# Grouped-query attention and gated feed-forward layer with two post layer norms

A Trainium2 kernel in Tile, and a series of changes to it. Each change is traced through the code, then its result is given.

For each of eight key groups the kernel takes 32 query positions of four heads at a time: TensorE forms the scores in a `pair` tile, VectorE masks and takes the maximum, ScalarE exponentiates into a `cp` piece, GpSimd scales it, and VectorE transposes 32×32 blocks into `x`. DMAs in `gather` reassemble `x` into `y`; a `Late` generator then multiplies `y` with the values and `wo` and adds into `res`, while an `Early` generator issues the next group's projections. Python counts matmul units in `run` to interleave scores, late and early work, and `keep_in_program_order` fixes that order on TensorE. `x` and `y` have one slot for each side (tiles 0 to 3, tiles 4 to 7), and `make_room` issues the readers of the older `y` before a tile's last scores. After the layer norm, gate and up products run as seven half-size products per block pair, followed by the down product and the second norm.

## The reference

~~~python
import numpy as np
import jax
import jax.numpy as jnp
def _softmax(x, axis=-1):
    return jax.nn.softmax(x, axis=axis)
def _gelu(x):
    return jax.nn.gelu(x, approximate=True)
def _silu(x):
    return jax.nn.silu(x)
def _sigmoid(x):
    return jax.nn.sigmoid(x)
def _layernorm(x, axis=-1, eps=1e-05):
    m = jnp.mean(x, axis=axis, keepdims=True)
    v = jnp.var(x, axis=axis, keepdims=True)
    return (x - m) / jnp.sqrt(v + eps)
def _scatter_add(tgt, idx, src, axis=0):
    return tgt.at[idx].add(src)
def _segment_sum(src, seg, n):
    return jax.ops.segment_sum(src, seg, n)
kernel_name = 'mk_seq_postln_d1_jaxref_r8_f17f9a'
def setup_inputs(seed: int=0):
    np.random.seed(seed)
    _w = jnp.asarray
    def _L0_attn_setup():
        import jax, jax.numpy as jnp
        import numpy as np
        H, KV, HD, HID = (32, 8, 128, 512)
        THETA, FACTOR, HI_FF, LO_FF, ORIG_MAX = (500000.0, 8.0, 4.0, 1.0, 1024)
        def _llama3_inv_freq():
            inv = 1.0 / THETA ** (np.arange(0, HD, 2, dtype=np.float64) / HD)
            wavelen = 2.0 * np.pi / inv
            low_wl = ORIG_MAX / LO_FF
            high_wl = ORIG_MAX / HI_FF
            smooth = (ORIG_MAX / wavelen - LO_FF) / (HI_FF - LO_FF)
            scaled = np.where(wavelen > low_wl, inv / FACTOR, inv)
            mid = (wavelen <= low_wl) & (wavelen >= high_wl)
            scaled = np.where(mid, (1 - smooth) * inv / FACTOR + smooth * inv, scaled)
            return scaled.astype(np.float32)
        def _rope_cos_sin(T):
            inv = _llama3_inv_freq()
            pos = np.arange(T, dtype=np.float32)
            freqs = pos[:, None] * inv[None, :]
            emb = np.concatenate([freqs, freqs], axis=-1)
            return (jnp.asarray(np.cos(emb)), jnp.asarray(np.sin(emb)))
        def _rotate_half(x):
            x1, x2 = jnp.split(x, 2, axis=-1)
            return jnp.concatenate([-x2, x1], axis=-1)
        key = jax.random.key(seed)
        ks = jax.random.split(key, 5)
        s = 1.0 / np.sqrt(HID)
        return {'x': jax.random.normal(ks[0], (1, 256, HID), jnp.float32), 'wq': jax.random.normal(ks[1], (HID, H * HD), jnp.float32) * s, 'wk': jax.random.normal(ks[2], (HID, KV * HD), jnp.float32) * s, 'wv': jax.random.normal(ks[3], (HID, KV * HD), jnp.float32) * s, 'wo': jax.random.normal(ks[4], (H * HD, HID), jnp.float32) * s}
    _L0_attn_in = _L0_attn_setup()
    def _L0_ffn_setup():
        import jax, jax.numpy as jnp
        import numpy as np
        RMS_EPS = 1e-05
        key = jax.random.key(seed)
        k1, k2, k3, k4 = jax.random.split(key, 4)
        B, S, H, I = (1, 256, 512, 1792)
        x = jax.random.normal(k1, (B, S, H), dtype=jnp.float32)
        ln_w = jnp.ones((H,), dtype=jnp.float32)
        gate_w = jax.random.normal(k2, (I, H), dtype=jnp.float32) * 0.02
        up_w = jax.random.normal(k3, (I, H), dtype=jnp.float32) * 0.02
        down_w = jax.random.normal(k4, (H, I), dtype=jnp.float32) * 0.02
        return {'x': x, 'ln_w': ln_w, 'gate_w': gate_w, 'up_w': up_w, 'down_w': down_w}
    _L0_ffn_in = _L0_ffn_setup()
    _d = {'L0_attn_x': _L0_attn_in['x'], 'L0_attn_wq': _L0_attn_in['wq'], 'L0_attn_wk': _L0_attn_in['wk'], 'L0_attn_wv': _L0_attn_in['wv'], 'L0_attn_wo': _L0_attn_in['wo'], 'L0_ffn_ln_w': _L0_ffn_in['ln_w'], 'L0_ffn_gate_w': _L0_ffn_in['gate_w'], 'L0_ffn_up_w': _L0_ffn_in['up_w'], 'L0_ffn_down_w': _L0_ffn_in['down_w']}
    _x0 = _d['L0_attn_x']
    _d['L0_attn_x'] = jax.random.normal(jax.random.fold_in(jax.random.key(seed), 1), (1, 1024, 512), dtype=_x0.dtype)
    del _x0
    return _d
def reference(L0_attn_x, L0_attn_wq, L0_attn_wk, L0_attn_wv, L0_attn_wo, L0_ffn_ln_w, L0_ffn_gate_w, L0_ffn_up_w, L0_ffn_down_w):
    def _L0_attn_ref(x, wq, wk, wv, wo):
        import jax, jax.numpy as jnp
        import numpy as np
        H, KV, HD, HID = (32, 8, 128, 512)
        THETA, FACTOR, HI_FF, LO_FF, ORIG_MAX = (500000.0, 8.0, 4.0, 1.0, 1024)
        def _llama3_inv_freq():
            inv = 1.0 / THETA ** (np.arange(0, HD, 2, dtype=np.float64) / HD)
            wavelen = 2.0 * np.pi / inv
            low_wl = ORIG_MAX / LO_FF
            high_wl = ORIG_MAX / HI_FF
            smooth = (ORIG_MAX / wavelen - LO_FF) / (HI_FF - LO_FF)
            scaled = np.where(wavelen > low_wl, inv / FACTOR, inv)
            mid = (wavelen <= low_wl) & (wavelen >= high_wl)
            scaled = np.where(mid, (1 - smooth) * inv / FACTOR + smooth * inv, scaled)
            return scaled.astype(np.float32)
        def _rope_cos_sin(T):
            inv = _llama3_inv_freq()
            pos = np.arange(T, dtype=np.float32)
            freqs = pos[:, None] * inv[None, :]
            emb = np.concatenate([freqs, freqs], axis=-1)
            return (jnp.asarray(np.cos(emb)), jnp.asarray(np.sin(emb)))
        def _rotate_half(x):
            x1, x2 = jnp.split(x, 2, axis=-1)
            return jnp.concatenate([-x2, x1], axis=-1)
        B, T, _ = x.shape
        q = (x @ wq).reshape(B, T, H, HD).transpose(0, 2, 1, 3)
        k = (x @ wk).reshape(B, T, KV, HD).transpose(0, 2, 1, 3)
        v = (x @ wv).reshape(B, T, KV, HD).transpose(0, 2, 1, 3)
        cos, sin = _rope_cos_sin(T)
        q = q * cos + _rotate_half(q) * sin
        k = k * cos + _rotate_half(k) * sin
        rep = H // KV
        k = jnp.repeat(k, rep, axis=1)
        v = jnp.repeat(v, rep, axis=1)
        scores = jnp.einsum('bhtd,bhsd->bhts', q, k) * (1.0 / np.sqrt(HD))
        mask = jnp.tril(jnp.ones((T, T), dtype=bool))
        scores = jnp.where(mask, scores, -jnp.inf)
        att = jax.nn.softmax(scores, axis=-1)
        out = jnp.einsum('bhts,bhsd->bhtd', att, v)
        out = out.transpose(0, 2, 1, 3).reshape(B, T, H * HD)
        return out @ wo
    def _L0_ffn_ref(x, ln_w, gate_w, up_w, down_w):
        import jax, jax.numpy as jnp
        import numpy as np
        RMS_EPS = 1e-05
        var = jnp.mean(jnp.square(x), axis=-1, keepdims=True)
        nx = x * jax.lax.rsqrt(var + RMS_EPS) * ln_w
        g = jnp.einsum('bsh,ih->bsi', nx, gate_w)
        u = jnp.einsum('bsh,ih->bsi', nx, up_w)
        return jnp.einsum('bsi,hi->bsh', jax.nn.silu(g) * u, down_w)
    x = L0_attn_x
    x = _layernorm(x + _L0_attn_ref(x, L0_attn_wq, L0_attn_wk, L0_attn_wv, L0_attn_wo), axis=-1)
    x = _layernorm(x + _L0_ffn_ref(x, L0_ffn_ln_w, L0_ffn_gate_w, L0_ffn_up_w, L0_ffn_down_w), axis=-1)
    return x
_drawn_inputs = setup_inputs
def setup_inputs(seed=0):
    import zlib
    import numpy as np
    out = dict(_drawn_inputs(seed))
    spreads = {'L0_ffn_ln_w': (1.0, 0.2)}
    factors = {}
    for name, (base, spread) in spreads.items():
        noise = np.random.default_rng([zlib.crc32(name.encode()), seed]).standard_normal(out[name].shape)
        drawn = base * np.exp(spread * noise) if base else spread * noise
        out[name] = jnp.asarray(drawn.astype(out[name].dtype))
    for name, factor in factors.items():
        out[name] = (out[name] * factor).astype(out[name].dtype)
    return out
~~~

## The kernel

This version passes the check below.

~~~python
import math
from collections import deque
from contextlib import ExitStack
import concourse.bass as bass
import concourse.tile as tile
from concourse import mybir
from concourse._compat import with_exitstack
from concourse.masks import make_identity
F32 = mybir.dt.float32
AF = mybir.ActivationFunctionType
ALU = mybir.AluOpType
AX = mybir.AxisListType
PSUM = bass.MemoryType.PSUM
P = 128
T = 1024
HID = 512
HEADS = 32
KV = 8
HD = 128
REP = HEADS // KV
INNER = 1792
NT = T // P
NC = HID // P
NI = INNER // P
W = 512
Q = 32
B = P // Q
VW = 2 * HD
EPS = 1e-5
MASKED = -3.0e38
ORDER = [7, 0, 6, 1, 5, 2, 4, 3]
ARRIVAL = 21
COPY = 3
HEAVY = 33 + 36 + 32
CARRIED = 16
AHEAD = 0
HELD = 6
KEPT = 8
MOST = 2.5
LEAST = 2
@with_exitstack
def kernel_body(
    ctx: ExitStack,
    tc: tile.TileContext,
    x: bass.AP,
    wq: bass.AP,
    wk: bass.AP,
    wv: bass.AP,
    wo: bass.AP,
    ln_w: bass.AP,
    gate_t: bass.AP,
    up_t: bass.AP,
    down_t: bass.AP,
    rope_cos: bass.AP,
    rope_sin: bass.AP,
    out: bass.AP,
):
    nc = tc.nc
    scale = 1.0 / math.sqrt(HD)
    def pool(name, bufs, **kw):
        return ctx.enter_context(tc.tile_pool(name=name, bufs=bufs, **kw))
    const = pool("const", 1)
    small = pool("small", 8)
    wide = pool("wide", 1)
    qp = pool("qp", 2)
    wp = pool("wp", 2)
    cp = pool("cp", 11)
    ps_s = pool("ps_s", 2, space=PSUM)
    ps_m = pool("ps_m", 4, space=PSUM)
    def matmul(*args, **kw):
        tc.keep_in_program_order(nc.tensor.matmul(*args, **kw))
    def turn(dst, src):
        tc.keep_in_program_order(nc.tensor.transpose(dst, src, ident))
    def pair(name):
        return ps_s.tile([P, 2 * W], F32, tag="pair", name=name)
    def mbank(name):
        return ps_m.tile([P, W], F32, tag="mbank", name=name)
    def stat(tag, name):
        return small.tile([P, 1], F32, tag=tag, name=name)
    def piece(name):
        return cp.tile([P, T], F32, tag="c", name=name)
    res = [const.tile([P, HID], F32, tag=f"res{i}", name=f"res{i}") for i in range(NT)]
    for i in range(NT):
        nc.sync.dma_start(res[i], x[i * P : (i + 1) * P, :])
    ident = const.tile([P, P], F32, tag="ident", name="ident")
    make_identity(nc, ident)
    mask = const.tile([P, Q], F32, tag="mask", name="mask")
    nc.gpsimd.memset(mask, 0.0)
    for h in range(REP):
        nc.gpsimd.affine_select(
            mask[h * Q : (h + 1) * Q, :],
            mask[h * Q : (h + 1) * Q, :],
            pattern=[[-1, Q]],
            base=0,
            channel_multiplier=1,
            compare_op=ALU.is_ge,
            fill=MASKED,
        )
    eps = const.tile([P, 2], F32, tag="eps", name="eps")
    nc.gpsimd.memset(eps[:, 0:1], EPS)
    nc.gpsimd.memset(eps[:, 1:2], EPS * EPS)
    lnw = const.tile([P, NC], F32, tag="lnw", name="lnw")
    mvs = const.tile([P, NT, 2], F32, tag="mvs", name="mvs")
    rs = const.tile([P, 2, NT], F32, tag="rs", name="rs")
    def statistics(i, mv, name):
        parts = small.tile([P, 6], F32, tag="bn", name=f"{name}_bn{i}")
        nc.vector.bn_stats(parts, res[i])
        nc.vector.bn_aggr(mv, parts)
    with ExitStack() as att:
        ap = att.enter_context(tc.tile_pool(name="ap", bufs=2))
        wqp = att.enter_context(tc.tile_pool(name="wqp", bufs=6))
        xy = att.enter_context(tc.tile_pool(name="xy", bufs=1))
        xT = wide.tile([P, NC, T], F32, tag="wide", name="xT")
        cos, sin = piece("cos"), piece("sin")
        wvs, wks, wqs, wos = {}, {}, {}, {}
        def load_wv(m):
            t = piece(f"wv{m}").rearrange("p (c f) -> p c f", c=NC)
            src = wv[:, m * VW : (m + 1) * VW]
            nc.sync.dma_start(t, src.rearrange("(c p) f -> p c f", p=P))
            wvs[m] = t
        def load_wk(g):
            t = ap.tile([P, NC, HD], F32, tag="wk", name=f"wk{g}")
            src = wk[:, g * HD : (g + 1) * HD]
            nc.sync.dma_start(t, src.rearrange("(c p) f -> p c f", p=P))
            nc.gpsimd.tensor_scalar(t, t, scale, 1.0, ALU.mult, ALU.mult)
            wks[g] = t
        def load_wq(n):
            if n >= HEADS:
                return
            t = wqp.tile([P, NC, HD], F32, tag="wq", name=f"wq{n}")
            src = wq[:, n * HD : (n + 1) * HD]
            nc.sync.dma_start(t, src.rearrange("(c p) f -> p c f", p=P))
            wqs[n] = t
        def load_wo(g):
            t = wp.tile([P, REP, HID], F32, tag="w", name=f"wo{g}")
            src = wo[g * REP * HD : (g + 1) * REP * HD, :]
            nc.sync.dma_start(t, src.rearrange("(c p) f -> p c f", p=P))
            wos[g] = t
        load_wk(0)
        load_wq(0)
        nc.sync.dma_start(cos, rope_cos)
        nc.sync.dma_start(sin, rope_sin)
        for n in range(1, 5):
            load_wq(n)
        load_wv(0)
        load_wk(1)
        load_wo(0)
        nc.sync.dma_start(lnw, ln_w.rearrange("(c p) -> p c", p=P))
        for i in range(NT):
            pt = mbank(f"xt_ps{i}").rearrange("p (c t) -> p c t", c=NC)
            for c in range(NC):
                turn(pt[:, c, :], res[i][:, c * P : (c + 1) * P])
            nc.vector.tensor_copy(xT[:, :, i * P : (i + 1) * P], pt)
        kTs, qTs, vs = {}, {}, {}
        def values(m, j):
            if j % 4 == 0:
                vs[m, j // 4] = piece(f"v{m}_{j // 4}").rearrange("p (j f) -> p j f", j=4)
            pv = mbank(f"v_ps{m}_{j}")[:, :VW]
            for c in range(NC):
                matmul(
                    pv,
                    lhsT=xT[:, c, j * P : (j + 1) * P],
                    rhs=wvs[m][:, c, :],
                    start=(c == 0),
                    stop=(c == NC - 1),
                )
                if c == NC - 1:
                    nc.scalar.copy(vs[m, j // 4][:, j % 4, :], pv)
                yield VW / W
        def project(dst, w, h, name):
            ts = slice(h * W, (h + 1) * W)
            ps = mbank(f"{name}_ps{h}")
            for c in range(NC):
                matmul(
                    ps,
                    lhsT=w[:, c, :],
                    rhs=xT[:, c, ts],
                    start=(c == 0),
                    stop=(c == NC - 1),
                )
                if c < NC - 1:
                    yield 1
            a = ap.tile([P, W], F32, tag="rope_a", name=f"{name}_a{h}")
            b = ap.tile([P, W], F32, tag="rope_b", name=f"{name}_b{h}")
            nc.vector.tensor_tensor(a, ps, cos[:, ts], ALU.mult)
            nc.vector.tensor_tensor(b[:64, :], ps[64:, :], sin[64:, ts], ALU.mult)
            nc.vector.tensor_tensor(b[64:, :], ps[:64, :], sin[:64, ts], ALU.mult)
            shape = "p (n q) -> p n q"
            if len(dst.shape) == 3:
                a, b = a.rearrange(shape, q=Q), b.rearrange(shape, q=Q)
            nc.gpsimd.tensor_tensor(dst, a, b, ALU.add)
            yield 1
        def project_keys(g, h):
            if h == 0:
                kTs[g] = piece(f"kT{g}")
            yield from project(kTs[g][:, h * W : (h + 1) * W], wks[g], h, f"k{g}")
        def project_queries(g, head, h):
            if head == 0 and h == 1:
                qTs[g] = qp.tile([P, T // Q, REP, Q], F32, tag="q", name=f"qT{g}")
            if h == 0:
                load_wq(g * REP + head + 5)
            n = W // Q
            dst = qTs[g][:, h * n : (h + 1) * n, head, :]
            yield from project(dst, wqs[g * REP + head], h, f"q{g}_{head}")
        def projections(g):
            keys = [(NC, project_keys(g, h)) for h in range(2)]
            return keys + [
                (NC, project_queries(g, a, h)) for h in (1, 0) for a in range(REP)
            ]
        def some_values(m, js):
            return [(NC * VW / W, values(m, j)) for j in js]
        def scores(g, t, qT, kT, x):
            n = (t + 1) * Q
            u = f"{g}_{t}"
            s = pair(f"s{u}")
            for k0 in range(0, n, W):
                k1 = min(n, k0 + W)
                matmul(
                    s[:, k0:k1],
                    lhsT=qT[:, t, :, :].rearrange("p h q -> p (h q)"),
                    rhs=kT[:, k0:k1],
                    start=True,
                    stop=True,
                )
            nc.vector.tensor_tensor(s[:, t * Q : n], s[:, t * Q : n], mask, ALU.add)
            nmax = stat("nmax", f"nmax{u}")
            nc.vector.tensor_reduce(nmax, s[:, :n], AX.X, ALU.max, negate=True)
            p = piece(f"p{u}")
            total = stat("total", f"total{u}")
            nc.scalar.activation(p[:, :n], s[:, :n], AF.Exp, bias=nmax, accum_out=total)
            share = stat("share", f"share{u}")
            nc.vector.reciprocal(share, total)
            nc.gpsimd.tensor_scalar(
                p[:, :n], p[:, :n], share, 1.0, ALU.mult, ALU.mult
            )
            nc.vector.transpose(
                x[:, : t + 1, t % B, :],
                p[:, :n].rearrange("p (b k) -> p b k", k=Q),
            )
        def side(i):
            return ("s", NT // 2) if i < NT // 2 else ("l", NT)
        def gather(g, i, x):
            tag, n = side(i)
            y = xy.tile([P, n, REP, P], F32, tag=f"y{tag}", name=f"y{g}_{i}")
            for h in range(REP):
                for b in range(B):
                    nc.sync.dma_start(
                        y[b * Q : (b + 1) * Q, : i + 1, h, :],
                        x[h * Q : (h + 1) * Q, b : B * (i + 1) : B, :, :].rearrange(
                            "p j t q -> p j (t q)"
                        ),
                    )
            return y
        def project_out(g, i, oT, u):
            y = mbank(f"y{u}")
            for h in range(REP):
                matmul(
                    y,
                    lhsT=oT[:, h * P : (h + 1) * P],
                    rhs=wos[g][:, h, :],
                    start=(h == 0),
                    stop=(h == REP - 1),
                )
                if h == REP - 1:
                    nc.vector.tensor_tensor(res[i], y, res[i], ALU.add)
                    parts[i] += 1
                    if parts[i] == KV:
                        statistics(i, mvs[:, ORDER.index(i), :], "ln1")
                yield 1
        held, store = [], []
        parts = [0] * NT
        class Late:
            def __init__(self, g, i, y, at):
                self.at = at + ARRIVAL
                self.weighed = False
                self.work = self.pieces(g, i, y)
            def pieces(self, g, i, y):
                u = f"{g}_{i}"
                o = mbank(f"o{u}")
                col = (g % 2) * HD
                keep = g == KV - 2 and len(held) < HELD
                for j in range(i + 1):
                    matmul(
                        o,
                        lhsT=vs[g // 2, j // 4][:, j % 4, col : col + HD],
                        rhs=y[:, j, :, :].rearrange("p h q -> p (h q)"),
                        start=(j == 0),
                        stop=(j == i),
                    )
                    if j < i:
                        yield 1
                if keep:
                    if len(held) % 2 == 0:
                        store.append(piece(f"held{len(held) // 2}"))
                    oT = store[-1][:, (len(held) % 2) * W :][:, :W]
                    held.append((REP, project_out(g, i, oT, u)))
                else:
                    oT = ap.tile([P, W], F32, tag="oT", name=f"oT{u}")
                nc.scalar.copy(oT, o)
                self.weighed = True
                self.at = now + COPY
                yield 1
                if not keep:
                    yield from project_out(g, i, oT, u)
        class Early:
            def __init__(self, pieces):
                self.total = sum(units for units, _ in pieces)
                self.work = (u for _, piece_of in pieces for u in piece_of)
                self.done = 0.0
            def step(self):
                units = next(self.work, 0)
                self.done += units
                return units
        now = 0.0
        late, tiles = deque(), []
        def make_room():
            nonlocal now
            while len(tiles) > 1 and not tiles[-2].weighed:
                units = next(late[0].work, 0)
                if not units:
                    late.popleft()
                now += units
        def run(until, early, pace, must=0, least=0, limit=None):
            nonlocal now
            limit = early.total if limit is None else limit
            filled = 0
            while now < until or filled < least:
                if late and late[0].at <= now:
                    units = next(late[0].work, 0)
                    if not units:
                        late.popleft()
                elif early.done < min(pace, limit) or (filled < least and early.done < limit):
                    units = early.step()
                else:
                    break
                now += units
                filled += units
            while early.done < must:
                now += early.step()
        for _, piece_of in projections(0):
            for _ in piece_of:
                pass
        for g in range(KV):
            todo = []
            if g == 0:
                todo += some_values(0, range(NT))
            if g + 1 < KV:
                m = g // 2 + 1
                half = range(4) if g % 2 == 0 else range(4, NT)
                more = projections(g + 1)
                todo += more[:7]
                if m < KV // 2:
                    todo += some_values(m, half)
                todo += more[7:]
            else:
                todo = held
            early = Early(todo)
            slots = T // Q
            slot = early.total + HEAVY
            if g == KV - 2:
                slot -= HELD * REP - CARRIED
            slot /= slots
            due = now
            for p, i in enumerate(ORDER):
                if p == 1 and g % 2 == 0 and g // 2 + 1 < KV // 2:
                    load_wv(g // 2 + 1)
                if p == 4 and g + 1 < KV:
                    load_wo(g + 1)
                if p == 4 and g + 2 < KV:
                    load_wk(g + 2)
                tag, n = side(i)
                x = xy.tile([P, n * B, B, Q], F32, tag=f"x{tag}", name=f"x{g}_{i}")
                for b in range(1, B):
                    nc.gpsimd.memset(x[:, i * B + b, :b, :], 0.0)
                for b in range(B):
                    t = i * B + b
                    if b == B - 1:
                        make_room()
                    scores(g, t, qTs[g], kTs[g], x)
                    now += (t + 1) * Q / W
                    if b == B - 1:
                        tiles.append(Late(g, i, gather(g, i, x), now))
                        late.append(tiles[-1])
                    due += slot
                    done = p * B + b + 1
                    if g + 1 < KV:
                        pace = early.total * (done + AHEAD) / slots
                        must = early.total - MOST * max(0, slots - AHEAD - done)
                        run(due, early, pace, must, LEAST)
                    else:
                        run(due, early, 0, 0, LEAST, early.total - KEPT)
                    due = min(due, now)
            assert g + 1 == KV or early.done == early.total
        while late:
            run(now + 1, early, early.total)
            if late and early.done >= early.total:
                now = max(now, late[0].at)
        while early.done < early.total:
            early.step()
    with ExitStack() as ffn:
        gp = ffn.enter_context(tc.tile_pool(name="gp", bufs=2))
        fp = ffn.enter_context(tc.tile_pool(name="fp", bufs=1))
        nT = wide.tile([P, NC, T], F32, tag="wide", name="nT")
        def factors(k0, k1):
            var = mvs[:, k0:k1, 1]
            nc.scalar.activation(rs[:, 0, k0:k1], var, AF.Sqrt, bias=eps[:, 0:1])
            nc.scalar.activation(
                rs[:, 1, k0:k1], var, AF.Sqrt, bias=eps[:, 1:2], scale=1.0 + EPS
            )
            nc.vector.reciprocal(rs[:, :, k0:k1], rs[:, :, k0:k1])
        def normed(k):
            i = ORDER[k]
            n = gp.tile([P, W], F32, tag="v4", name=f"n{i}")
            nc.vector.tensor_scalar(
                n, res[i], mvs[:, k, 0:1], rs[:, 1, k : k + 1], ALU.subtract, ALU.mult
            )
            pt = mbank(f"nt_ps{i}").rearrange("p (c t) -> p c t", c=NC)
            for c in range(NC):
                turn(pt[:, c, :], n[:, c * P : (c + 1) * P])
            nc.vector.tensor_tensor(
                nT[:, :, i * P : (i + 1) * P],
                pt,
                lnw.unsqueeze(2).to_broadcast([P, NC, P]),
                ALU.mult,
            )
        for k0, k1 in ((0, 6), (6, 7)):
            factors(k0, k1)
            for k in range(k0, k1):
                normed(k)
        half = NC // 2
        t0, t1 = slice(0, W), slice(W, T)
        a11, a12 = nT[:, :half, t0], nT[:, half:, t0]
        a21, a22 = nT[:, :half, t1], nT[:, half:, t1]
        sums = qp.tile([P, 4, half, W], F32, tag="q", name="ns")
        s1, s2, s3, s4 = (sums[:, k] for k in range(4))
        nc.vector.tensor_tensor(s1, a21, a22, ALU.add)
        def blocks(m, k, src):
            w = piece(f"w{k}_{m}").rearrange("p (c h f) -> p c h f", c=NC, h=2)
            for h in range(2):
                c0 = (m + h * NI // 2) * P
                nc.sync.dma_start(
                    w[:, :, h, :],
                    src[:, c0 : c0 + P].rearrange("(c p) f -> p c f", p=P),
                )
            b11, b12 = w[:, :half, 0, :], w[:, :half, 1, :]
            b21, b22 = w[:, half:, 0, :], w[:, half:, 1, :]
            t = piece(f"t{k}_{m}").rearrange("p (n c f) -> p n c f", n=4, c=half)
            u1, u2, u3, u4 = (t[:, n] for n in range(4))
            nc.gpsimd.tensor_tensor(u1, b12, b11, ALU.subtract)
            nc.gpsimd.tensor_tensor(u2, b22, u1, ALU.subtract)
            nc.gpsimd.tensor_tensor(u3, b22, b12, ALU.subtract)
            nc.gpsimd.tensor_tensor(u4, u2, b21, ALU.subtract)
            return b11, b21, b22, u1, u2, u3, u4
        def product(out, w, x):
            for c in range(half):
                matmul(
                    out,
                    lhsT=w[:, c, :],
                    rhs=x[:, c, :],
                    start=(c == 0),
                    stop=(c == half - 1),
                )
            return out
        def lower(m, k, w):
            u = f"{k}_{m}"
            pb = pair(f"pb{u}")
            p4 = product(pb[:, W:], w[6], a22)
            p5 = product(pb[:, :W], w[3], s1)
            return p5, p4
        def strassen(m, k, w, p5, p4, c11, c12, c21, c22):
            b11, b21, b22, u1, u2, u3, u4 = w
            u = f"{k}_{m}"
            def bank(name):
                return mbank(f"{name}{u}")
            def kept(tag):
                return gp.tile([P, W], F32, tag=tag, name=f"{tag}{u}")
            p1, p2 = product(bank("p1"), b11, a11), product(bank("p2"), b21, a12)
            p1s, v2, v3, v4 = kept("p1s"), kept("v2"), kept("v3"), kept("v4")
            nc.scalar.copy(p1s, p1)
            nc.vector.tensor_tensor(c11, p2, p1s, ALU.add)
            p6 = product(bank("p6"), u2, s2)
            nc.vector.tensor_tensor(v2, p6, p1s, ALU.add)
            nc.vector.tensor_tensor(v4, p5, v2, ALU.add)
            p7 = product(bank("p7"), u3, s3)
            nc.vector.tensor_tensor(v3, p7, v2, ALU.add)
            nc.vector.tensor_tensor(c22, p5, v3, ALU.add)
            nc.vector.tensor_tensor(c21, v3, p4, ALU.subtract)
            p3 = product(bank("p3"), b22, s4)
            nc.vector.tensor_tensor(c12, p3, v4, ALU.add)
        hT = {}
        for m in range(NI // 2):
            wg, wu = blocks(m, "g", gate_t), blocks(m, "u", up_t)
            pg, pu = lower(m, "g", wg), lower(m, "u", wu)
            if m == 0:
                factors(NT - 1, NT)
                normed(NT - 1)
                nc.vector.tensor_tensor(s2, s1, a11, ALU.subtract)
                nc.vector.tensor_tensor(s3, a11, a21, ALU.subtract)
                nc.vector.tensor_tensor(s4, a12, s2, ALU.subtract)
            for k in (m, m + NI // 2):
                hT[k] = fp.tile([P, T], F32, tag=f"h{k}", name=f"hT{k}")
            at = [(m, t0), (m + NI // 2, t0), (m, t1), (m + NI // 2, t1)]
            gs = [
                fp.tile([P, W], F32, tag=f"g{n}", name=f"g{n}_{m}") for n in range(4)
            ]
            strassen(m, "g", wg, *pg, *gs)
            for g in gs:
                nc.scalar.activation(g, g, AF.Silu)
            hs = [hT[k][:, ts] for k, ts in at]
            strassen(m, "u", wu, *pu, *hs)
            for g, h in zip(gs, hs):
                nc.gpsimd.tensor_tensor(h, h, g, ALU.mult)
            if m == 0:
                for k, i in enumerate(ORDER):
                    nc.vector.tensor_scalar(
                        res[i],
                        res[i],
                        mvs[:, k, 0:1],
                        rs[:, 0, k : k + 1],
                        ALU.subtract,
                        ALU.mult,
                    )
        wd, at = [], 0
        for name, rows, t in (
            ("wd0", 8, qp.tile([P, 8, W], F32, tag="q", name="wd0")),
            ("wd1", 4, wp.tile([P, 4, W], F32, tag="w", name="wd1")),
            ("wd2", 2, wp.tile([P, 4, W], F32, tag="w", name="wd2")),
        ):
            for r in range(0, rows, 2):
                nc.sync.dma_start(
                    t[:, r : r + 2, :],
                    down_t[at * P : (at + 2) * P, :].rearrange("(c p) f -> p c f", p=P),
                )
                wd += [t[:, r, :], t[:, r + 1, :]]
                at += 2
        for i in range(NT):
            y = mbank(f"f{i}")
            for m in range(NI):
                matmul(
                    y,
                    lhsT=hT[m][:, i * P : (i + 1) * P],
                    rhs=wd[m],
                    start=(m == 0),
                    stop=(m == NI - 1),
                )
            nc.vector.tensor_tensor(res[i], y, res[i], ALU.add)
            mv = small.tile([P, 2], F32, tag="mv", name=f"ln2_mv{i}")
            statistics(i, mv, "ln2")
            r = stat("rstd", f"ln2_r{i}")
            nc.scalar.activation(r, mv[:, 1:2], AF.Sqrt, bias=eps[:, 0:1])
            nc.vector.reciprocal(r, r)
            o = gp.tile([P, W], F32, tag="v2", name=f"o{i}")
            nc.vector.tensor_scalar(o, res[i], mv[:, 0:1], r, ALU.subtract, ALU.mult)
            nc.sync.dma_start(out[i * P : (i + 1) * P, :], o)
def _rope_tables():
    import numpy as np
    theta, factor, hi_ff, lo_ff, orig_max = 500000.0, 8.0, 4.0, 1.0, 1024
    inv = 1.0 / theta ** (np.arange(0, HD, 2, dtype=np.float64) / HD)
    wavelen = 2.0 * np.pi / inv
    low_wl = orig_max / lo_ff
    high_wl = orig_max / hi_ff
    smooth = (orig_max / wavelen - lo_ff) / (hi_ff - lo_ff)
    scaled = np.where(wavelen > low_wl, inv / factor, inv)
    mid = (wavelen <= low_wl) & (wavelen >= high_wl)
    scaled = np.where(mid, (1 - smooth) * inv / factor + smooth * inv, scaled)
    freqs = np.arange(T, dtype=np.float32)[:, None] * scaled.astype(np.float32)[None, :]
    cos, sin = np.cos(freqs).T, np.sin(freqs).T
    return (
        np.ascontiguousarray(np.concatenate([cos, cos])),
        np.ascontiguousarray(np.concatenate([sin, -sin])),
    )
def kernel(**inputs):
    import numpy as np
    from concourse import bacc
    from concourse.bass_utils import run_bass_kernel_spmd
    given = {k: np.asarray(a) for k, a in inputs.items()}
    cos, sin = _rope_tables()
    arrays = {
        "x": given["L0_attn_x"].reshape(T, HID),
        "wq": given["L0_attn_wq"],
        "wk": given["L0_attn_wk"],
        "wv": given["L0_attn_wv"],
        "wo": given["L0_attn_wo"],
        "ln_w": given["L0_ffn_ln_w"],
        "gate_t": given["L0_ffn_gate_w"].T,
        "up_t": given["L0_ffn_up_w"].T,
        "down_t": given["L0_ffn_down_w"].T,
        "rope_cos": cos,
        "rope_sin": sin,
    }
    arrays = {k: np.ascontiguousarray(a) for k, a in arrays.items()}
    nc = bacc.Bacc("TRN2", target_bir_lowering=False, num_devices=1)
    args = [
        nc.dram_tensor(k, a.shape, mybir.dt.from_np(a.dtype), kind="ExternalInput").ap()
        for k, a in arrays.items()
    ]
    out = nc.dram_tensor("out", (T, HID), F32, kind="ExternalOutput").ap()
    with tile.TileContext(nc) as tc:
        kernel_body(tc, *args, out)
    r = run_bass_kernel_spmd(nc, [arrays], core_ids=[0])
    return r.results[0]["out"].reshape(1, T, HID)
~~~

## The check

Each version is built for the chip and then run in the instruction-level simulator with its race detector on. The run must end, and the outputs must be finite and agree with the reference within bounds. A version can fail by a data race (a PSUM bank conflict among them), a semaphore race, a deadlock, NaN or inf, wrong values, a read of memory that it has not written, or a refusal by the build. The simulator fills memory that was never written with NaN and refuses most reads of bytes that still belong to an earlier tile. Tile gives a tile its slot at its first write; tiles of one tag take their slots in the order in which the code first writes them, while other ready work may be reordered; a deadlock over slots is found when the kernel is built.

## Change 1, to the kernel above

~~~diff
--- before.py
+++ after.py
@@ -32,11 +32,10 @@
 ARRIVAL = 21
 COPY = 3
 HEAVY = 33 + 36 + 32
-CARRIED = 16
-AHEAD = 0
+CARRIED = 24
+AHEAD = 3
 HELD = 6
 KEPT = 8
-MOST = 2.5
 LEAST = 2
 @with_exitstack
 def kernel_body(
@@ -140,7 +139,7 @@
         load_wq(0)
         nc.sync.dma_start(cos, rope_cos)
         nc.sync.dma_start(sin, rope_sin)
-        for n in range(1, 5):
+        for n in range(1, 4):
             load_wq(n)
         load_wv(0)
         load_wk(1)
@@ -195,17 +194,17 @@
                 kTs[g] = piece(f"kT{g}")
             yield from project(kTs[g][:, h * W : (h + 1) * W], wks[g], h, f"k{g}")
         def project_queries(g, head, h):
-            if head == 0 and h == 1:
+            if head == h == 0:
                 qTs[g] = qp.tile([P, T // Q, REP, Q], F32, tag="q", name=f"qT{g}")
             if h == 0:
-                load_wq(g * REP + head + 5)
+                load_wq(g * REP + head + 4)
             n = W // Q
             dst = qTs[g][:, h * n : (h + 1) * n, head, :]
             yield from project(dst, wqs[g * REP + head], h, f"q{g}_{head}")
         def projections(g):
             keys = [(NC, project_keys(g, h)) for h in range(2)]
             return keys + [
-                (NC, project_queries(g, a, h)) for h in (1, 0) for a in range(REP)
+                (NC, project_queries(g, a, h)) for a in range(REP) for h in range(2)
             ]
         def some_values(m, js):
             return [(NC * VW / W, values(m, j)) for j in js]
@@ -272,7 +271,6 @@
         class Late:
             def __init__(self, g, i, y, at):
                 self.at = at + ARRIVAL
-                self.weighed = False
                 self.work = self.pieces(g, i, y)
             def pieces(self, g, i, y):
                 u = f"{g}_{i}"
@@ -297,7 +295,6 @@
                 else:
                     oT = ap.tile([P, W], F32, tag="oT", name=f"oT{u}")
                 nc.scalar.copy(oT, o)
-                self.weighed = True
                 self.at = now + COPY
                 yield 1
                 if not keep:
@@ -312,19 +309,12 @@
                 self.done += units
                 return units
         now = 0.0
-        late, tiles = deque(), []
-        def make_room():
-            nonlocal now
-            while len(tiles) > 1 and not tiles[-2].weighed:
-                units = next(late[0].work, 0)
-                if not units:
-                    late.popleft()
-                now += units
-        def run(until, early, pace, must=0, least=0, limit=None):
+        late = deque()
+        def run(until, early, pace, least=0, limit=None):
             nonlocal now
             limit = early.total if limit is None else limit
             filled = 0
-            while now < until or filled < least:
+            while now < until:
                 if late and late[0].at <= now:
                     units = next(late[0].work, 0)
                     if not units:
@@ -335,11 +325,12 @@
                     break
                 now += units
                 filled += units
-            while early.done < must:
+            while early.done < min(pace - 2, limit):
                 now += early.step()
         for _, piece_of in projections(0):
             for _ in piece_of:
                 pass
+        load_wq(REP + 4)
         for g in range(KV):
             todo = []
             if g == 0:
@@ -357,8 +348,12 @@
             early = Early(todo)
             slots = T // Q
             slot = early.total + HEAVY
-            if g == KV - 2:
-                slot -= HELD * REP - CARRIED
+            if g == 0:
+                slot -= CARRIED
+            elif g == KV - 2:
+                slot -= HELD * REP
+            elif g == KV - 1:
+                slot -= KEPT
             slot /= slots
             due = now
             for p, i in enumerate(ORDER):
@@ -374,21 +369,16 @@
                     nc.gpsimd.memset(x[:, i * B + b, :b, :], 0.0)
                 for b in range(B):
                     t = i * B + b
-                    if b == B - 1:
-                        make_room()
                     scores(g, t, qTs[g], kTs[g], x)
                     now += (t + 1) * Q / W
                     if b == B - 1:
-                        tiles.append(Late(g, i, gather(g, i, x), now))
-                        late.append(tiles[-1])
+                        late.append(Late(g, i, gather(g, i, x), now))
                     due += slot
                     done = p * B + b + 1
                     if g + 1 < KV:
-                        pace = early.total * (done + AHEAD) / slots
-                        must = early.total - MOST * max(0, slots - AHEAD - done)
-                        run(due, early, pace, must, LEAST)
+                        run(due, early, early.total * (done + AHEAD) / slots, LEAST)
                     else:
-                        run(due, early, 0, 0, LEAST, early.total - KEPT)
+                        run(due, early, 0, LEAST, early.total - KEPT)
                     due = min(due, now)
             assert g + 1 == KV or early.done == early.total
         while late:
~~~

The change drops `make_room` and `weighed`, reorders query projections head by head, shortens the `wq` prefetch, and repaces `run` with new constants. Two things are to be checked: whether the matmuls that free a `y` slot precede, in TensorE order, all work that depends on the next `gather` into it, and whether `held` has all its entries when the last group's `Early` sums its total.

`gather(6, 7)` needs the single `yl` slot, which `Late(5, 4)` frees with its fifth weighing matmul. Groups 1 to 5 budget 149 units for 149 units of work, so the backlog persists: stepping `run`, group 5 ends with 6 units of `Late(5, 5)` and 7 of `Late(5, 2)` queued first, making that matmul late unit 18. In group 6 `slot` is (40 + 101 - 24) / 32. Thirteen slots give 47.5 units, overshot by under one before a last forced early unit; scores take 15.2, the early work before it 17, so 16 late units precede `scores(6, 5)`.

Without that weighing `gather(6, 7)` waits, its `x` keeps `xl`, and tile 6's `x` stays unwritten. Three untransposed `p` (t = 24 to 26), `cos`, `sin`, two `kT` and four `v` fill all 11 `cp` slots. t = 27 lacks a `p`; its scores and those of t = 4 hold both `pair` slots. `scores(6, 5)` waits, with the weighing behind it in program order.

`held` is short too: a budget of 44 late units less 30 queued leaves 14, enough for two of six entries. That needs a run to show; the circle stops the build.

Verdict: it deadlocks.

Result: the version deadlocked.

~~~text
DeadlockException: Deadlock detected!
Tile wo7_5664 (needed by I-5665, InstDMACopy from kernel.py::136) is waiting for a slot of tag 'w' of pool 'wp' (bufs=2); all of that tag's slots are held by wo5_4049, wo6_4875.
Tile x6_6_5479 (needed by I-5480, InstMemset from kernel.py::369) is waiting for a slot of tag 'xl' of pool 'xy' (bufs=1); all of that tag's slots are held by x6_7_5286.
Tile y6_7_5361 (needed by I-5362, InstDMACopy from kernel.py::246) is waiting for a slot of tag 'yl' of pool 'xy' (bufs=1); all of that tag's slots are held by y5_4_5163.
Tile x6_1_5571 (needed by I-5572, InstMemset from kernel.py::369) is waiting for a slot of tag 'xs' of pool 'xy' (bufs=1); all of that tag's slots are held by x6_0_5379.
[cut]
~~~

## Change 2, to the kernel above

~~~diff
--- before.py
+++ after.py
@@ -32,11 +32,10 @@
 ARRIVAL = 21
 COPY = 3
 HEAVY = 33 + 36 + 32
-CARRIED = 16
-AHEAD = 0
+CARRIED = 24
+AHEAD = 3
 HELD = 6
 KEPT = 8
-MOST = 2.5
 LEAST = 2
 @with_exitstack
 def kernel_body(
@@ -140,7 +139,7 @@
         load_wq(0)
         nc.sync.dma_start(cos, rope_cos)
         nc.sync.dma_start(sin, rope_sin)
-        for n in range(1, 5):
+        for n in range(1, 4):
             load_wq(n)
         load_wv(0)
         load_wk(1)
@@ -195,17 +194,17 @@
                 kTs[g] = piece(f"kT{g}")
             yield from project(kTs[g][:, h * W : (h + 1) * W], wks[g], h, f"k{g}")
         def project_queries(g, head, h):
-            if head == 0 and h == 1:
+            if head == h == 0:
                 qTs[g] = qp.tile([P, T // Q, REP, Q], F32, tag="q", name=f"qT{g}")
             if h == 0:
-                load_wq(g * REP + head + 5)
+                load_wq(g * REP + head + 4)
             n = W // Q
             dst = qTs[g][:, h * n : (h + 1) * n, head, :]
             yield from project(dst, wqs[g * REP + head], h, f"q{g}_{head}")
         def projections(g):
             keys = [(NC, project_keys(g, h)) for h in range(2)]
             return keys + [
-                (NC, project_queries(g, a, h)) for h in (1, 0) for a in range(REP)
+                (NC, project_queries(g, a, h)) for a in range(REP) for h in range(2)
             ]
         def some_values(m, js):
             return [(NC * VW / W, values(m, j)) for j in js]
@@ -324,7 +323,7 @@
             nonlocal now
             limit = early.total if limit is None else limit
             filled = 0
-            while now < until or filled < least:
+            while now < until:
                 if late and late[0].at <= now:
                     units = next(late[0].work, 0)
                     if not units:
@@ -335,11 +334,12 @@
                     break
                 now += units
                 filled += units
-            while early.done < must:
+            while early.done < min(pace - 2, limit):
                 now += early.step()
         for _, piece_of in projections(0):
             for _ in piece_of:
                 pass
+        load_wq(REP + 4)
         for g in range(KV):
             todo = []
             if g == 0:
@@ -357,8 +357,12 @@
             early = Early(todo)
             slots = T // Q
             slot = early.total + HEAVY
-            if g == KV - 2:
-                slot -= HELD * REP - CARRIED
+            if g == 0:
+                slot -= CARRIED
+            elif g == KV - 2:
+                slot -= HELD * REP - 4
+            elif g == KV - 1:
+                slot -= KEPT
             slot /= slots
             due = now
             for p, i in enumerate(ORDER):
@@ -384,11 +388,9 @@
                     due += slot
                     done = p * B + b + 1
                     if g + 1 < KV:
-                        pace = early.total * (done + AHEAD) / slots
-                        must = early.total - MOST * max(0, slots - AHEAD - done)
-                        run(due, early, pace, must, LEAST)
+                        run(due, early, early.total * (done + AHEAD) / slots, LEAST)
                     else:
-                        run(due, early, 0, 0, LEAST, early.total - KEPT)
+                        run(due, early, 0, LEAST, early.total - KEPT)
                     due = min(due, now)
             assert g + 1 == KV or early.done == early.total
         while late:
~~~

The change reorders query projections head by head, prefetches `wq` four heads ahead plus one extra load, and repaces `run` while keeping `make_room`. Two things are to be checked: whether the positional arguments passed to `run` bind so that every `held` projection is issued, and whether each `load_wq` tile obtains a `wqp` slot and arrives without waiting on a projection queued behind its reader.

`run` keeps `must=0, least=0, limit=None`, so `LEAST` lands in the unread `must`. In the last group `early.total - KEPT` lands in `least` and `limit` becomes `early.total`; with `pace` 0, early work passes through `filled < least and early.done < limit`. Before t = 15 of group 6, `make_room` drains `late` until `tiles[-2]`, which is `Late(6, 2)`, is weighed. So `held` has six entries, the total is 24, and `while early.done < early.total` issues any rest. In earlier groups `pace - 2` at done = 32 is at least 41.75 against 40, so all projections are forced out.

`wqs` 0 to 3 are loaded up front, and head n - 4 loads n. `load_wq(REP + 4)` adds one unread tile for n = 8. With 6 `wqp` slots a load waits at most for the tiles up to six loads earlier, each of which is that unread tile or one read by head n - 5 or older. Both halves of a head now run together, so those readers precede head n - 4 on TensorE.

`make_room` also still places the readers of the older `y` before each tile's last scores.

Verdict: it passes the check.

Result: the version passed the check.

## Change 3, on top of change 2

~~~diff
--- before.py
+++ after.py
@@ -319,7 +319,7 @@
                 if not units:
                     late.popleft()
                 now += units
-        def run(until, early, pace, must=0, least=0, limit=None):
+        def run(until, early, pace, least=0, limit=None):
             nonlocal now
             limit = early.total if limit is None else limit
             filled = 0
@@ -378,8 +378,6 @@
                     nc.gpsimd.memset(x[:, i * B + b, :b, :], 0.0)
                 for b in range(B):
                     t = i * B + b
-                    if b == B - 1:
-                        make_room()
                     scores(g, t, qTs[g], kTs[g], x)
                     now += (t + 1) * Q / W
                     if b == B - 1:
~~~

The change removes the unused `must` parameter, so `LEAST` and `early.total - KEPT` bind to `least` and `limit`, and stops calling `make_room`. Two things are to be checked: whether the last group's `Early` total covers every `held` projection, and whether the matmuls reading a `y` tile precede, in TensorE order, all work that needs the next `gather` into its slot.

`LEAST` now binds to `least` and the last group's `limit` is `early.total - KEPT`. `Early(todo)` sums `held` at the start of group 7. Group 6 budgets 40 + 101 - 20 = 121 units; scores take 33 and early work 40, leaving 48 late units. Stepping `run`, 30 are already queued from group 5, and six weighings need 27 more. So `held` is short and its missing projections are never issued.

`y` fails earlier. `gather(6, 7)` needs the `yl` slot of `Late(5, 4)`, whose fifth weighing is late unit 18, after 6 units of `Late(5, 5)` and 7 of `Late(5, 2)`. Thirteen slots of 3.78 give 49.2 units, overshot by under one before a last forced early unit; less 15.2 of scores and the 17 of early work before it, 17 late units precede `scores(6, 5)`.

So `x` of tile 7 keeps `xl`, and `p` for t = 24 to 26 cannot be transposed. With `cos`, `sin`, two `kT` and four `v` they fill 11 `cp` slots. Scores of t = 27 and t = 4 hold both `pair` slots, `scores(6, 5)` waits, and the fifth weighing is queued behind it. The build finds this circle before any run.

Verdict: it deadlocks.

Result: the version deadlocked.

~~~text
DeadlockException: Deadlock detected!
Tile wo7_5668 (needed by I-5669, InstDMACopy from kernel.py::136) is waiting for a slot of tag 'w' of pool 'wp' (bufs=2); all of that tag's slots are held by wo5_4049, wo6_4875.
Tile x6_6_5481 (needed by I-5482, InstMemset from kernel.py::378) is waiting for a slot of tag 'xl' of pool 'xy' (bufs=1); all of that tag's slots are held by x6_7_5286.
Tile y6_7_5361 (needed by I-5362, InstDMACopy from kernel.py::246) is waiting for a slot of tag 'yl' of pool 'xy' (bufs=1); all of that tag's slots are held by y5_4_5163.
Tile x6_1_5574 (needed by I-5575, InstMemset from kernel.py::378) is waiting for a slot of tag 'xs' of pool 'xy' (bufs=1); all of that tag's slots are held by x6_0_5379.
[cut]
~~~

## Change 4, on top of change 2

~~~diff
--- before.py
+++ after.py
@@ -35,8 +35,7 @@
 CARRIED = 24
 AHEAD = 3
 HELD = 6
-KEPT = 8
-LEAST = 2
+KEPT = 14
 @with_exitstack
 def kernel_body(
     ctx: ExitStack,
@@ -241,14 +240,20 @@
         def gather(g, i, x):
             tag, n = side(i)
             y = xy.tile([P, n, REP, P], F32, tag=f"y{tag}", name=f"y{g}_{i}")
-            for h in range(REP):
-                for b in range(B):
-                    nc.sync.dma_start(
-                        y[b * Q : (b + 1) * Q, : i + 1, h, :],
-                        x[h * Q : (h + 1) * Q, b : B * (i + 1) : B, :, :].rearrange(
-                            "p j t q -> p j (t q)"
-                        ),
-                    )
+            for b in range(B):
+                to, of = y[b * Q : (b + 1) * Q], x[:, b : B * (i + 1) : B, :, :]
+                if i + 1 < REP:
+                    for j in range(i + 1):
+                        nc.sync.dma_start(
+                            to[:, j, :, :].rearrange("r h q -> h r q"),
+                            of[:, j, :, :].rearrange("p t q -> p (t q)"),
+                        )
+                else:
+                    for h in range(REP):
+                        nc.sync.dma_start(
+                            to[:, : i + 1, h, :],
+                            of[h * Q : (h + 1) * Q].rearrange("p j t q -> p j (t q)"),
+                        )
             return y
         def project_out(g, i, oT, u):
             y = mbank(f"y{u}")
@@ -262,16 +267,13 @@
                 )
                 if h == REP - 1:
                     nc.vector.tensor_tensor(res[i], y, res[i], ALU.add)
-                    parts[i] += 1
-                    if parts[i] == KV:
+                    if g == KV - 1:
                         statistics(i, mvs[:, ORDER.index(i), :], "ln1")
                 yield 1
         held, store = [], []
-        parts = [0] * NT
         class Late:
             def __init__(self, g, i, y, at):
                 self.at = at + ARRIVAL
-                self.weighed = False
                 self.work = self.pieces(g, i, y)
             def pieces(self, g, i, y):
                 u = f"{g}_{i}"
@@ -296,7 +298,6 @@
                 else:
                     oT = ap.tile([P, W], F32, tag="oT", name=f"oT{u}")
                 nc.scalar.copy(oT, o)
-                self.weighed = True
                 self.at = now + COPY
                 yield 1
                 if not keep:
@@ -311,30 +312,21 @@
                 self.done += units
                 return units
         now = 0.0
-        late, tiles = deque(), []
-        def make_room():
+        late = deque()
+        def run(until, early, pace):
             nonlocal now
-            while len(tiles) > 1 and not tiles[-2].weighed:
-                units = next(late[0].work, 0)
-                if not units:
-                    late.popleft()
-                now += units
-        def run(until, early, pace, must=0, least=0, limit=None):
-            nonlocal now
-            limit = early.total if limit is None else limit
-            filled = 0
+            pace = min(pace, early.total)
             while now < until:
                 if late and late[0].at <= now:
                     units = next(late[0].work, 0)
                     if not units:
                         late.popleft()
-                elif early.done < min(pace, limit) or (filled < least and early.done < limit):
+                elif early.done < pace:
                     units = early.step()
                 else:
                     break
                 now += units
-                filled += units
-            while early.done < min(pace - 2, limit):
+            while early.done < pace - 2:
                 now += early.step()
         for _, piece_of in projections(0):
             for _ in piece_of:
@@ -348,22 +340,15 @@
                 m = g // 2 + 1
                 half = range(4) if g % 2 == 0 else range(4, NT)
                 more = projections(g + 1)
-                todo += more[:7]
+                todo += more[:5]
                 if m < KV // 2:
                     todo += some_values(m, half)
-                todo += more[7:]
+                todo += more[5:]
             else:
                 todo = held
             early = Early(todo)
             slots = T // Q
-            slot = early.total + HEAVY
-            if g == 0:
-                slot -= CARRIED
-            elif g == KV - 2:
-                slot -= HELD * REP - 4
-            elif g == KV - 1:
-                slot -= KEPT
-            slot /= slots
+            slot = (early.total + HEAVY - (CARRIED if g == 0 else 0)) / slots
             due = now
             for p, i in enumerate(ORDER):
                 if p == 1 and g % 2 == 0 and g // 2 + 1 < KV // 2:
@@ -378,21 +363,17 @@
                     nc.gpsimd.memset(x[:, i * B + b, :b, :], 0.0)
                 for b in range(B):
                     t = i * B + b
-                    if b == B - 1:
-                        make_room()
                     scores(g, t, qTs[g], kTs[g], x)
                     now += (t + 1) * Q / W
                     if b == B - 1:
-                        tiles.append(Late(g, i, gather(g, i, x), now))
-                        late.append(tiles[-1])
+                        late.append(Late(g, i, gather(g, i, x), now))
                     due += slot
                     done = p * B + b + 1
                     if g + 1 < KV:
-                        run(due, early, early.total * (done + AHEAD) / slots, LEAST)
+                        run(due, early, early.total * (done + AHEAD) / slots)
                     else:
-                        run(due, early, 0, LEAST, early.total - KEPT)
+                        run(due, early, (early.total - KEPT) * done / slots)
                     due = min(due, now)
-            assert g + 1 == KV or early.done == early.total
         while late:
             run(now + 1, early, early.total)
             if late and early.done >= early.total:
~~~

The change issues `gather` copies per `j` for small `i`, drops `make_room` and `parts`, ties `statistics` to the last group, and repaces the schedule. Two things are to be checked: whether the destination rearranged `"r h q -> h r q"` puts each row of `x` at its partition and head of `y`, and whether `statistics` reads `res[i]` after every group's addition, `held` ones included.

For i < 4 the tile `y` is `[P, 4, REP, P]`, so one partition holds 4 * 4 * 128 = 2048 elements. In `to[:, j, :, :]` r steps one partition, h steps 128 elements and q steps 1. `rearrange("r h q -> h r q")` makes dim 0 four steps of 128 inside a partition and moves the partitions to dim 1. The order does match row h * 32 + r of `x`, but the Trainium skill, "DMA: Bandwidth & Descriptors", says the partition is taken from dim 0 only. Tile 7 takes the `else`; tile 0 of group 0 issues the first such copy, and the build refuses it.

`statistics` is misplaced as well. With six entries `held` totals 24 units, and `(early.total - KEPT) * done / slots` ends at 10. The addition of (6, 6) is unit 12, issued after the loop over `ORDER`. `Late(7, 6)` joins at done = 12, with 20 slots of 3.9 units left against 21 for `ARRIVAL`, so its `statistics` reads `res[6]` first.

Also, `while early.done < pace - 2` now guarantees only `early.total - 2`. Neither shows at the build; the refused copy does.

Verdict: the build refuses it.

Result: the version was refused by the build.

~~~text
ValueError: I-513: neuron-cc cannot compile the DMA traced at kernel.py:247. Its destination access pattern on y0_0_512 is [[128, 4], [2048, 32], [1, 128]] ([step, count] in elements, after Bass reshaped it to match the other side), starting at element 0. Dim 0 has a step of 128, but dim 0 on SB visits partitions, which are 2048 elements apart in this tensor. To stay inside one partition, make that partition dim 0 with a count of 1 and put the steps in later dims, for example tile[p : p + 1, :].rearrange("o (a b) -> o a b", b=...). To visit several partitions, step a multiple of 2048 elements, or issue one DMA for each step of dim 0.
  line 583, in kernel: r = run_bass_kernel_spmd(nc, [arrays], core_ids=[0])
~~~
